# A change to a kernel

A Trainium2 kernel in raw Bass. Each change is traced through the code before it is run; then its result is given, and at the end why.

## The inputs

From the reference program:

~~~python
kernel_name = 'mk_seq_postln_d4_jaxref_r8_6eb67b'
~~~

The reference program's inputs, by name, type and shape:

~~~text
L0_attn_x: float32 [16, 256, 128]
L0_attn_Wq: float32 [128, 128]
L0_attn_bq: float32 [128]
L0_attn_Wk: float32 [128, 128]
L0_attn_bk: float32 [128]
L0_attn_Wv: float32 [128, 128]
L0_attn_bv: float32 [128]
L0_attn_Wo: float32 [128, 128]
L0_attn_bo: float32 [128]
L0_ffn_router_w: float32 [128, 8]
L0_ffn_w1: float32 [8, 128, 512]
L0_ffn_b1: float32 [8, 512]
L0_ffn_w2: float32 [8, 512, 128]
L0_ffn_b2: float32 [8, 128]
L1_attn_W: float32 [384, 128]
L1_attn_b: float32 [384]
L1_ffn_W_r: float32 [128, 128]
L1_ffn_W_k: float32 [128, 128]
L1_ffn_W_v: float32 [128, 128]
L1_ffn_mu_r: float32 [128]
L1_ffn_mu_k: float32 [128]
L2_attn_Wq: float32 [128, 128]
L2_attn_Wk: float32 [128, 128]
L2_attn_Wv: float32 [128, 128]
L2_attn_Wo: float32 [128, 128]
L2_ffn_W_r: float32 [128, 128]
L2_ffn_W_k: float32 [128, 128]
L2_ffn_W_v: float32 [128, 128]
L2_ffn_mu_r: float32 [128]
L2_ffn_mu_k: float32 [128]
L3_attn_W_q: float32 [128, 64]
L3_attn_W_k: float32 [128, 64]
L3_attn_W_v: float32 [128, 64]
L3_attn_W_o: float32 [64, 128]
L3_ffn_gate_w: float32 [16, 128]
L3_ffn_w1: float32 [16, 128, 512]
L3_ffn_w2: float32 [16, 512, 128]
~~~

## The kernel

This version passes the check below. Parts that the changes do not touch are left out, as marked.

~~~python
from contextlib import ExitStack
import numpy as np
import concourse.bass as bass
from concourse import mybir
P = 128
D = 128
SEQS = 16
S = 256
TILES = SEQS * S // P
HEADS = 16
DH = D // HEADS
SLOTS = 4
EPS = 1e-5
E0 = 8
F = 512
FC = F // P
CAP0 = SEQS * S
ROOM0 = CAP0 + S
GROUPS0 = 2 * SEQS + E0 - 1
# ... lines 20 to 25 stand in the diff
U32 = mybir.dt.uint32
ALU = mybir.AluOpType
ACT = mybir.ActivationFunctionType
AX = mybir.AxisListType
# ... lines 30 to 33 left out
class Seq:
    def __init__(self, n, slot, least, turn):
        self.n, self.slot, self.least, self.turn = n, slot, least, turn
    def back(self, k):
        return self.n - (k if isinstance(self.n, int) else min(k, self.least))
def sweep(eng, lags, step, n=SEQS, lead=0):
    def peeled(s):
        step(lambda k: Seq(s - k, (s - k) % SLOTS, s - k, (s - k) // SLOTS) if 0 <= s - k < n else None)
    first = lags - 1 + lead
    full = n - first
    for s in range(first):
        peeled(s)
    with eng.Fori(0, full // SLOTS) as i:
        for c in range(SLOTS):
            s0 = first + c
            step(lambda k: Seq(SLOTS * i + (s0 - k), (s0 - k) % SLOTS, s0 - k,
                               i + (s0 - k) // SLOTS))
    for s in range(first + full // SLOTS * SLOTS, n + lags - 1):
        peeled(s)
# ... lines 53 to 56 left out
        self.res, self.res_sb = slots("res", [P, 2, D]), sem("res_sb" + name)
# ... lines 58 to 64 left out
def wait(eng, sem, n):
    if isinstance(n, int) and n <= 0:
        return
    eng.wait_ge(sem, n)
def wait_apart(eng, sem, n, passed):
    wait(eng, sem, n)
    eng.sem_inc(passed, 1)
def post_norm_stack(nc, x, mats, cols, rows, router0, pack0,
                    w_l3, wo_l3, gate, pack3, out):
    with ExitStack() as ctx:
        def sb(name, shape, dt=F32, at=ctx):
            return at.enter_context(nc.sbuf_tensor(name, shape, dt))
        def sem(name):
            return ctx.enter_context(nc.semaphore(name))
        xg = sb("xg", [P, TILES, D])
# ... lines 80 to 83 left out
        ident = sb("ident", [P, P])
        ident16 = sb("ident16", [P, P], BF16)
        ones = sb("ones", [P, P])
        upto = sb("upto", [P, 2, P])
        hide_k = sb("hide_k", [P, P], BF16)
# ... lines 89 to 101 stand in the diff
        LD = 64
        rw0 = sb("rw0", [P, E0])
        rw3 = sb("rw3", [P, E3])
        wl = sb("wl", [P, 3, LD])
        wo = sb("wo", [P, D])
        iota_e = sb("iota_e", [P, EM])
        iota_g = sb("iota_g", [P, NG])
        base0 = sb("base0", [P, 2, E0])
        base3 = sb("base3", [P, 2, E3])
# ... lines 111 to 117 stand in the diff
        lg = [sb(f"lg{i}", [P, 2, EM]) for i in range(2)]
        top = [sb(f"top{i}", [P, 2, 8]) for i in range(2)]
        topi = [sb(f"topi{i}", [P, 2, 8], U32) for i in range(2)]
# ... lines 121 to 125 left out
        pick = [sb(f"pick{i}", [P, 2, 2, EM]) for i in range(2)]
        pl = [sb(f"pl{i}", [P, 4, 2]) for i in range(2)]
# ... lines 128 to 134 stand in the diff
        run = [sb(f"run{i}", [P, EM]) for i in range(2)]
        with ExitStack() as mem:
# ... lines 137 to 153 left out
        p0 = psum("p0", [P, 512])
# ... lines 155 to 158 left out
        passed = sem("passed")
        consts = sem("consts")
# ... lines 161 to 166 left out
        x_loaded = [sem(f"x_loaded{i}") for i in range(SLOTS)]
        xt_ps = sem("xt_ps")
# ... lines 169 to 198 left out
        CONSTS = 11
        cleared = sem("cleared")
        xr_loaded = [sem(f"xr_loaded{i}") for i in range(SLOTS)]
# ... lines 202 to 210 left out
        def load_x(sp, q, done, normed):
            if normed == "mixed":
                wait_apart(sp, mixed.ln_x, 2 * (q.n + 1), passed)
            else:
                if normed:
                    wait_apart(sp, ln_x, 2 * (normed - SEQS + q.n + 1), passed)
                else:
                    sp.wait_ge(x_first, 16)
# ... lines 219 to 229 stand in the diff
        def norm_stats(dve, q, done, of=None):
            of = of or every
            dve.wait_ge(of.res_sb, done + q.n + 1)
            for t in range(2):
                nc.vector.bn_stats(of.st[q.slot][:, t, :], of.res[q.slot][:, t, :]).then_inc(of.ln_st, 1)
            for t in range(2):
                wait_apart(dve, of.ln_st, 2 * (done + q.n) + 1 + t, passed)
                nc.vector.bn_aggr(of.mv[q.slot][:, t, :], of.st[q.slot][:, t, :]).then_inc(of.ln_mv, 1)
        def norm_rstd(pool, q, done, of=None):
            of = of or every
            wait_apart(pool, of.ln_mv, 2 * (done + q.n + 1), passed)
            nc.gpsimd.tensor_scalar(of.ve[q.slot][:, :, :], of.mv[q.slot][:, :, 1:2], EPS, None,
                                    ALU.add).then_inc(of.ln_ve, 1)
            pool.wait_ge(of.ln_ve, done + q.n + 1)
            nc.gpsimd.tensor_tensor(of.rstd[q.slot][:, :, :], of.ve[q.slot][:, :, :],
                                    half[:, :].unsqueeze(2), ALU.pow).then_inc(of.ln_rs, 1)
# ... lines 246 to 255 left out
        def heads_sync(sp, a, g, n, routed):
            def step(at):
# ... lines 258 to 264 left out
                if (q := at(1)):
# ... lines 266 to 268 left out
                    wait_apart(sp, to_scr, 16 * (a + q.n + 1), passed)
                    wait_apart(sp, ts_ps, 16 * (a + q.back(3)), passed)
                    sp.wait_ge(stack_zero, SLOTS * (2 if a == 0 else 3))
                    for first, n_rows in ((0, 24), (24, 16), (40, 8)):
                        src = scr[q.slot, 0:n_rows // DH, 0].rearrange("t (d h) k -> t d (h k)", h=HEADS)
                        sp.dma_start(qs[q.slot][first:first + n_rows, :, :].rearrange("r h k -> r (h k)"), src).then_inc(stacked[q.slot], 16)
                        src = scr[q.slot, 3 - n_rows // DH, 1].rearrange("(d h) k -> d (h k)", h=HEADS)
                        sp.dma_start(ks[q.slot][first:first + n_rows, :, :].rearrange("r h k -> r (h k)"),
                                     src.unsqueeze(0).to_broadcast([n_rows // DH, DH, HEADS * S])
                                     ).then_inc(stacked[q.slot], 16)
# ... lines 279 to 285 stand in the diff
                b, kt = j // 2, j % 2
                pe.wait_ge(stacked[q.slot], SPLITS * (a // SLOTS + q.turn + 1))
                pe.wait_ge(mrows[q.slot], 32 * (a // SLOTS + q.turn + 1))
# ... lines 289 to 335 left out
            def between(at, j, u):
# ... lines 337 to 371 left out
                if routed and (j, u) == (3, 0) and (q := at(5)):
# ... lines 373 to 376 left out
                    if at(4):
# ... lines 378 to 386 stand in the diff
                        if at(5):
                            pe.wait_ge(xrt_sb, at(5).n + 1)
                        ranks_tensor(pe, q, 0, E0, p0[:, S:S + 2 * E0])
                    if (q := at(5)):
# ... lines 391 to 394 left out
                        if at(4):
                            pe.wait_ge(res_sb, n_of(layer) + at(4).n + 1)
# ... lines 397 to 424 left out
            def step(at):
                for j in range(8):
                    for u in range(2):
                        if (q := at(2) if j >= T0 else at(3)):
                            scores_t(q, (j - T0) % 8, u)
                        if (q := at(1) if j >= M0 else at(2)):
                            scores_m(q, (j - M0) % 8, u)
                        between(at, j, u)
                    if (q := at(2) if j >= V0 else at(3)):
                        times_v(q, (j - V0) % 8)
# ... lines 435 to 579 left out
        def heads_pool(pool, a, n, layer, routed):
# ... lines 581 to 585 left out
            def step(at):
                if (q := at(4)):
# ... lines 588 to 594 stand in the diff
                    nc.gpsimd.tensor_tensor(rem[s][:, :, :], qk[s][:, :, :], parts[s][:, 0, :, :],
# ... lines 596 to 599 left out
                if layer == 0 and (q := at(3)):
# ... lines 601 to 603 left out
                    wait(pool, res_sb, q.back(3))
                    for t in range(2):
                        ins = nc.gpsimd.tensor_tensor(xb[q.slot][:, t:t + 1, :], xg[:, bass.ds(2 * q.n + t, 1), :],
# ... lines 607 to 613 stand in the diff
            kq = [sb(f"kq{i}", [P, 2, S], F32, mem) for i in range(2)]
# ... lines 615 to 660 left out
            def step(at):
                if (q := at(0)):
                    copy_xt(act, q, g)
                at = behind(at, 1)
                if (q := at(1)):
                    s = q.slot % 2
                    act.wait_ge(s1_nb, 2 * q.n + 2)
                    wait(act, y1_ps, q.back(1))
                    for t in range(2):
                        nc.scalar.activation(e1[s][:, t, :], (pt1, pm1)[s][:, t * S:t * S + S], ACT.Exp,
                                             bias=nb1[s][:, t:t + 1], scale=1.0 / D,
                                             accum_out=sum1[s][:, t:t + 1]).then_inc(e1_sb, 1)
                if (q := at(0)):
                    act.wait_ge(kq_ps, q.n + 1)
                    wait(act, s1_ps, q.back(1))
                    for i, b in enumerate(("bq1", "bk1")):
                        nc.scalar.activation(kq[q.slot % 2][:, i, :], p1[:, i * S:i * S + S], ACT.Identity,
                                             bias=col(b)).then_inc(kq_sb, 1)
            sweep(act, 6, step)
        def single_vector(dve, n):
# ... lines 681 to 749 left out
            def step(at):
                if (q := at(0)):
                    copy_xt(act, q, g)
                    act.wait_ge(xt_sb, g + q.n + 1)
                    wait(act, mix_sb, 2 * (a + q.back(1)))
                    for c in range(2):
                        nc.scalar.mul(before[q.slot % 2][:, c, :], xt[q.slot][:, 0:S],
                                      omu[:, 2 * layer - 2 + c:2 * layer - 1 + c]).then_inc(before_sb, 1)
                at = behind(at, 1)
                if (q := at(1)):
                    act.wait_ge(r_ps, a + q.n + 1)
                    nc.scalar.activation(rs[q.slot][:, :, :], p1[:, 0:S].rearrange("p (t d) -> p t d", t=2),
                                         ACT.Sigmoid).then_inc(r_sb, 1)
                    act.wait_ge(k_ps, a + q.n + 1)
                    wait(act, ka_sb, a + q.back(1))
                    nc.scalar.activation(kr[q.slot % 2][:, :], pt0[:, 0:S], ACT.Relu).then_inc(kr_sb, 1)
# ... lines 766 to 790 left out
            def step(at):
                at = behind(at, 1)
                if (q := at(1)):
                    s = q.slot % 2
                    pool.wait_ge(kr_sb, a + q.n + 1)
                    wait(pool, vf_ps, a + q.back(1))
                    nc.gpsimd.tensor_tensor(ka[s][:, :], kr[s][:, :], kr[s][:, :], ALU.mult).then_inc(ka_sb, 1)
                if (q := at(2)):
                    norm_rstd(pool, q, n)
            sweep(pool, 5, step)
        def norm_pool(pool, n, lags, lag):
            def step(at):
                if (q := at(lag)):
                    norm_rstd(pool, q, n)
# ... lines 805 to 901 left out
        def linear_vector(dve, n):
            def step(at):
# ... lines 904 to 941 left out
                if (q := at(2)):
# ... lines 943 to 947 left out
                    last.then_inc(res_sb, 1)
                    norm_stats(dve, q, n)
            sweep(dve, 5, step)
        def load_x_routed(sp, g, n, before, each):
            def step(at):
                if (q := at(0)):
                    wait_apart(sp, scattered[q.slot], before // SLOTS + each * q.turn, passed)
                    load_x(sp, q, g, n)
            sweep(sp, 3, step)
        def load_x_only(sp, lags, g, n):
            def step(at):
# ... lines 959 to 968 stand in the diff
        oh_sb, sel_sb, rank_ps, rank_sb, pick_sb, pl_sb = (sem(s) for s in (
# ... lines 970 to 972 left out
        zeroed = sem("zeroed")
        scattered = [sem(f"scattered{i}") for i in range(SLOTS)]
        def route_tensor(pe, a, g, E, rw):
            def step(at):
                if (q := at(0)):
                    wait(pe, xt_sb, g + q.n)
                    transpose_x(pe, q, g)
                if (q := at(1)):
                    ranks_tensor(pe, q, a, E, pt0)
                if (q := at(0)):
                    pe.wait_ge(xt_sb, g + q.n + 1)
                    wait(pe, lg_sb, a + q.n)
                    for t in range(2):
                        last = pe.matmul(p1[:, t * E:t * E + E], xt[q.slot][:, 1 + t * P:1 + t * P + P], rw[:, :],
                                         start=True, stop=True)
                    last.then_inc(lg_ps, 1)
            sweep(pe, 3, step)
        def route_scalar(act, a, g, E):
            def step(at):
                if (q := at(0)):
                    copy_xt(act, q, g)
                if (q := at(1)):
                    exp_gaps(act, q, a, E)
# ... lines 996 to 1030 left out
        def put(dve, q, a, E, choices, base, bank, part):
# ... lines 1032 to 1036 left out
            of_seq = bass.ds(2 * q.n, 2)
# ... lines 1038 to 1046 left out
            elif choices == 2:
                e2 = sm[s][:, 0, :]
                if part == 2:
# ... lines 1050 to 1052 left out
                    nc.vector.tensor_tensor(gs[s][:, :, 0:E], eg[s][:, :, 0:E], oh[s][:, 1, :, 0:E],
                                            ALU.mult).then_inc(wt_sb, 1)
                elif part == 3:
                    dve.wait_ge(rank_sb, k + 1)
                    for i in range(2):
                        nc.vector.tensor_tensor(pick[s][:, i, :, 0:E], oh[s][:, i, :, 0:E], rank[s][:, :, 0:E],
                                                ALU.mult).then_inc(pick_sb, 1)
                    dve.wait_ge(wt_sb, w0 + 1)
                    nc.vector.tensor_reduce(e2, gs[s][:, :, 0:E], AX.X, ALU.add).then_inc(wt_sb, 1)
                elif part == 4:
                    dve.wait_ge(pick_sb, 2 * (k + 1))
                    nc.vector.tensor_reduce(both, pick[s][:, :, :, 0:E], AX.X, ALU.add).then_inc(pl_sb, 1)
                    dve.wait_ge(wt_sb, w0 + 2)
                    nc.vector.tensor_scalar(sm[s][:, 1, :], e2, 1.0, None, ALU.add).then_inc(wt_sb, 1)
                elif part == 5:
# ... lines 1068 to 1075 stand in the diff
                    dve.wait_ge(wt_sb, w0 + 4)
                    nc.vector.tensor_tensor(weight[:, of_seq, 1:2], e2.unsqueeze(2), weight[:, of_seq, 0:1],
                                            ALU.mult).then_inc(wt_sb, 1)
            else:
                keep, lost, all_e, inv_e = (sm[s][:, i, :] for i in range(4))
                if part == 2:
                    dve.wait_ge(rank_ps, k + 1)
                    nc.vector.tensor_tensor(pick[s][:, 0, :, 0:E], oh[s][:, 0, :, 0:E], r,
                                            ALU.mult).then_inc(rank_sb, 1)
                    nc.vector.tensor_tensor(pick[s][:, 1, :, 0:E], oh[s][:, 0, :, 0:E], base[:, :, :],
                                            ALU.mult).then_inc(pick_sb, 1)
                    dve.wait_ge(eg_sb, k + 1)
                    nc.vector.tensor_reduce(all_e, eg[s][:, :, 0:E], AX.X, ALU.add).then_inc(wt_sb, 1)
                elif part == 3:
                    dve.wait_ge(rank_sb, k + 1)
                    dve.wait_ge(pick_sb, 2 * SEQS + q.n + 1)
                    nc.vector.tensor_reduce(both, pick[s][:, :, :, 0:E], AX.X, ALU.add).then_inc(pl_sb, 1)
                    dve.wait_ge(wt_sb, w0 + 1)
                    nc.vector.reciprocal(inv_e, all_e).then_inc(wt_sb, 1)
                elif part == 4:
                    dve.wait_ge(pl_sb, k + 1)
                    nc.vector.tensor_scalar(keep, pl[s][:, 0, :], float(CAP3), None, ALU.is_le).then_inc(wt_sb, 1)
                    nc.vector.scalar_tensor_tensor(pl[s][:, 2, :], pl[s][:, 0, :], float(CAP3), pl[s][:, 1, :],
                                                   ALU.min, ALU.add).then_inc(wt_sb, 1)
# ... lines 1100 to 1106 stand in the diff
                    dve.wait_ge(wt_sb, w0 + 6)
                    nc.vector.tensor_tensor(pl[s][:, 3, :], lost, keep, ALU.mult).then_inc(wt_sb, 1)
                elif part == 7:
                    dve.wait_ge(wt_sb, w0 + 7)
                    wait(dve, scattered[q.slot], 64 * (SEQS // SLOTS) + 32 * q.turn)
                    nc.vector.tensor_tensor(place[q.slot][:, 0, :], pl[s][:, 3, :], dump[:, of_seq],
                                            ALU.add).then_inc(place_sb, 1)
# ... lines 1114 to 1117 left out
            def step(at):
                for part in range(8):
                    if (q := at(0)):
                        choose(dve, q, a, E, choices, part)
                    if (q := at(1)):
                        put(dve, q, a, E, choices, base, pt0[:, 0:2 * E], part)
            sweep(dve, 3, step)
        def ranks_tensor(pe, q, a, E, bank):
            pe.wait_ge(sel_sb, a + q.n + 1)
            pe.wait_ge(seen_sb, a // SEQS + a + q.n + 1)
# ... lines 1128 to 1134 left out
        def exp_gaps(act, q, a, E):
# ... lines 1136 to 1153 stand in the diff
        up_i = sb("up_i", [P, E0], I32)
        grp_i = sb("grp_i", [P, E0], I32)
        grp = sb("grp", [P, E0])
        cum = sb("cum", [P, E0])
        past = sb("past", [P, NG, E0])
        spent = sb("spent", [P, NG, E0])
        g_e = sb("g_e", [P, NG])
        g_b = sb("g_b", [P, NG])
        g_j = sb("g_j", [P, NG])
# ... lines 1163 to 1173 stand in the diff
        def list_tensor(pe):
            pe.wait_ge(seen_sb, SEQS + 1)
            pe.wait_ge(lg_sb, SEQS)
            pe.matmul(p1[:, 0:E0], ones16[:, :], seen[0][:, 0:E0], start=True, stop=True).then_inc(count_ps, 1)
        def list_vector(dve):
            done = [0]
            def chain(ins):
                done[0] += 1
                ins.then_inc(list_sb, 1)
                dve.wait_ge(list_sb, done[0])
# ... lines 1184 to 1194 left out
            chain(v.tensor_tensor(spent[:, :, :], past[:, :, :], grp[:, :].unsqueeze(1).to_broadcast([P, NG, E0]),
                                  ALU.mult))
            chain(v.tensor_reduce(g_b[:, :], spent[:, :, :], AX.X, ALU.add))
            chain(v.tensor_tensor(g_j[:, :], iota_g[:, :], g_b[:, :], ALU.subtract))
            chain(v.tensor_scalar(g_o[:, :], g_j[:, :], float(S), None, ALU.mult))
            chain(v.scalar_tensor_tensor(g_b[:, :], g_e[:, :], float(ROOM0), g_o[:, :], ALU.mult, ALU.add))
            chain(v.tensor_copy(g_off[:, :], g_b[:, :]))
# ... lines 1202 to 1287 stand in the diff
                                  start=True, stop=True).then_inc(he_ps, 1)
                if (q := at(2)):
                    wait(pe, yt_sb, a + q.n)
# ... lines 1291 to 1295 left out
                if (q := at(3)):
                    pe.wait_ge(yt_sb, a + q.n + 1)
                    wait(pe, ye_sb, a + q.n)
# ... lines 1299 to 1302 left out
        def experts_scalar(act, a, T, n, biased):
            hb = [pt0, pt1, pm0, pm1]
            def step(at):
                if (q := at(1)):
                    wait(act, yt_ps, a + q.back(1))
                    for c in range(FC):
                        act.wait_ge(he_ps, 4 * (a + q.n) + c + 1)
                        nc.scalar.activation(he[q.slot % 2][:, c, 0:T], hb[c][:, 0:T], ACT.Gelu_apprx_tanh,
                                             bias=we[q.slot][:, B1_AT + c:B1_AT + c + 1] if biased else zero_col[:, :]
                                             ).then_inc(he_sb, 1)
# ... lines 1313 to 1323 stand in the diff
                    if biased:
                        nc.vector.tensor_scalar(yt[q.slot % 2][:, 0:T], po0[:, 0:T], we[q.slot][:, B2_AT:B2_AT + 1],
                                                None, ALU.add).then_inc(yt_sb, 1)
                    else:
# ... lines 1328 to 1376 stand in the diff
                            nc.vector.scalar_tensor_tensor(part[q.slot % 2][:, t:t + 1, :], yr[q.slot][:, t, 0:1, :],
                                                           wrow[q.slot][:, t, 0:1], src[:, t:t + 1, :],
                                                           ALU.mult, ALU.add).then_inc(part_sb, 1)
                        dve.wait_ge(part_sb, 2 * (q.n + 1))
                        src = part[q.slot % 2][:, :, :]
                    for t in range(2):
                        last = nc.vector.scalar_tensor_tensor(mixed.res[q.slot][:, t:t + 1, :],
                                                              yr[q.slot][:, t, choices - 1:choices, :],
                                                              wrow[q.slot][:, t, choices - 1:choices],
                                                              src[:, t:t + 1, :], ALU.mult, ALU.add)
                    last.then_inc(mixed.res_sb, 1)
# ... lines 1388 to 1400 stand in the diff
        @block.sync
        def _(sp):
            sp.dma_start(xg[:, 0:2 * FIRST, :], x[0:2 * FIRST].rearrange("t p d -> p t d")).then_inc(x_first, 16)
            sp.dma_start(wm[:, :, :], mats.rearrange("p (m d) -> p m d", d=D)).then_inc(w_in, 16)
            sp.dma_start(cv[:, :], cols).then_inc(w_in, 16)
            sp.dma_start(row1[:, :], rows).then_inc(w_in, 16)
# ... lines 1407 to 1411 left out
            sp.dma_start(xg[:, 2 * FIRST:, :], x[2 * FIRST:].rearrange("t p d -> p t d")).then_inc(x_in, 16)
# ... lines 1413 to 1424 stand in the diff
            load_x_only(sp, 4, 5 * N, 5 * N)
            load_x_routed(sp, 6 * N, 6 * N, 64 * N, 32)
            experts_sync(sp, NG, False)
            store_out(sp, N)
        @block.tensor
        def _(pe):
            pe.wait_ge(w_in, W_IN)
            pe.wait_ge(consts, CONSTS)
# ... lines 1433 to 1457 left out
        def _(dve):
            for i in range(SLOTS):
# ... lines 1460 to 1462 left out
                nc.vector.memset(ks[i][MAX_AT:MAX_AT + 3, :, :].rearrange("p h k -> p (h k)").bitcast(F32),
                                 float(np.uint32(0x3F803F80).view(np.float32))).then_inc(consts_v, 1)
            dve.wait_ge(w_in, W_IN)
            nc.vector.tensor_scalar(omu[:, :], cv[:, COLS.index("mr1"):COLS.index("mr1") + 4], -1.0, 1.0,
                                    ALU.mult, ALU.add).then_inc(consts_v, 1)
# ... lines 1468 to 1474 left out
            count_from_zero()
# ... lines 1476 to 1482 stand in the diff
            linear_vector(dve, 5 * N)
# ... lines 1484 to 1497 stand in the diff
            for t in (upto[:, 0, :], upto16[:, :]):
                g.affine_select(out=t, in_=t, compare_op=ALU.is_ge, fill=0.0, base=0,
                                pattern=[[1, P]], channel_multiplier=-1).then_inc(consts, 1)
            g.affine_select(out=hide_k[:, :], in_=hide_k[:, :], compare_op=ALU.is_ge, fill=HIDE, base=0,
                            pattern=[[1, P]], channel_multiplier=-1).then_inc(consts, 1)
            g.affine_select(out=hide_q[:, :], in_=hide_q[:, :], compare_op=ALU.is_ge, fill=HIDE, base=0,
                            pattern=[[-1, P]], channel_multiplier=1).then_inc(consts, 1)
            ig = {"allow_small_or_imprecise_dtypes": True}
            g.iota(iota_e[:, :], [[1, EM]], base=0, channel_multiplier=0, **ig).then_inc(consts, 1)
            g.iota(iota_g[:, :], [[1, NG]], base=0, channel_multiplier=0, **ig).then_inc(consts, 1)
# ... lines 1508 to 1521 stand in the diff
    import concourse.bacc as _bacc
# ... lines 1523 to 1566 left out
~~~

## The check

Each version is built for the chip and then run in the instruction-level simulator with its race detector on. The run must end, and the outputs must be finite and agree with the reference within bounds. A version can fail by a data race, a semaphore race, a deadlock, NaN or inf, wrong values, a read of memory that it has not written, or a refusal by the build. The simulator fills memory that was never written with NaN and refuses most reads of bytes that still belong to an earlier tile.

## Change 1, to the kernel above

~~~diff
--- before.py
+++ after.py
@@ -20,6 +20,8 @@
 E3 = 16
 CAP3 = 320
 HIDE = -1e30
+RW = D + 4
+SPARE = SLOTS * 4 * P
 F32 = mybir.dt.float32
 BF16 = mybir.dt.bfloat16
 I32 = mybir.dt.int32
@@ -89,13 +91,13 @@
         hide_q = sb("hide_q", [P, P], BF16)
         half = sb("half", [P, 2])
         omu = sb("omu", [P, 4])
-        xs = [sb(f"xs{i}", [P, 2, D]) for i in range(SLOTS)]
+        xs = [sb(f"xs{i}", [P, 2, RW]) for i in range(SLOTS)]
         xt = [sb(f"xt{i}", [P, 1 + S]) for i in range(SLOTS)]
         every = Norm(sb, sem, "")
         mixed = Norm(sb, sem, "_m")
         res, res_sb, ln_x = every.res, every.res_sb, every.ln_x
         zero_col = sb("zero_col", [P, 1])
-        xr = [sb(f"xr{i}", [P, 2, D]) for i in range(SLOTS)]
+        xr = [sb(f"xr{i}", [P, 2, 2, RW]) for i in range(SLOTS)]
         xrt = [sb(f"xrt{i}", [P, S]) for i in range(2)]
         EM = max(E0, E3)
         NG = GROUPS0 + 1
@@ -111,7 +113,7 @@
         dump = sb("dump", [P, TILES])
         upto16 = sb("upto16", [P, P], BF16)
         ones16 = sb("ones16", [P, P], BF16)
-        zt = sb("zt", [P, CAP3])
+        zt = sb("zt", [P, CAP3 * RW // P])
         STACK, MAX_AT = 48, 96
         ks = [sb(f"ks{i}", [MAX_AT + 3, HEADS, S], BF16) for i in range(SLOTS)]
         va = [sb(f"va{i}", [P, 2, HEADS, 32]) for i in range(SLOTS)]
@@ -128,7 +130,6 @@
         gap = [sb(f"gap{i}", [P, 2, EM]) for i in range(2)]
         eg = [sb(f"eg{i}", [P, 2, EM]) for i in range(2)]
         place = [sb(f"place{i}", [P, 2, 2], U32) for i in range(SLOTS)]
-        places = sb("places", [P, TILES, 2], U32)
         weight = sb("weight", [P, TILES, 2])
         sm = [sb(f"sm{i}", [P, 4, 2]) for i in range(2)]
         gs = [sb(f"gs{i}", [P, 2, EM]) for i in range(2)]
@@ -219,11 +220,11 @@
                     if not (isinstance(q.n, int) and q.n < FIRST):
                         sp.wait_ge(x_in, 16)
             wait_apart(sp, xt_ps, done + q.back(3), passed)
-            sp.dma_start(xs[q.slot][:, :, :], xg[:, bass.ds(2 * q.n, 2), :]).then_inc(x_loaded[q.slot], 16)
+            sp.dma_start(xs[q.slot][:, :, 0:D], xg[:, bass.ds(2 * q.n, 2), :]).then_inc(x_loaded[q.slot], 16)
         def transpose_x(pe, q, done):
             pe.wait_ge(x_loaded[q.slot], 16 * (done // SLOTS + q.turn + 1))
-            pe.transpose(p0[:, 0:P], xs[q.slot][:, 0, :], ident[:, :])
-            pe.transpose(p0[:, P:S], xs[q.slot][:, 1, :], ident[:, :]).then_inc(xt_ps, 1)
+            pe.transpose(p0[:, 0:P], xs[q.slot][:, 0, 0:D], ident[:, :])
+            pe.transpose(p0[:, P:S], xs[q.slot][:, 1, 0:D], ident[:, :]).then_inc(xt_ps, 1)
         def copy_xt(act, q, done):
             act.wait_ge(xt_ps, done + q.n + 1)
             nc.scalar.copy(xt[q.slot][:, 1:1 + S], p0[:, 0:S]).then_inc(xt_sb, 1)
@@ -279,7 +280,9 @@
                 if routed and (q := at(5)):
                     wait_apart(sp, ln_x, 2 * (n + q.n + 1), passed)
                     wait_apart(sp, scattered[q.slot], 64 * q.turn, passed)
-                    sp.dma_start(xr[q.slot][:, :, :], xg[:, bass.ds(2 * q.n, 2), :]).then_inc(xr_loaded[q.slot], 16)
+                    for c in range(2):
+                        sp.dma_start(xr[q.slot][:, c, :, 0:D], xg[:, bass.ds(2 * q.n, 2), :]
+                                     ).then_inc(xr_loaded[q.slot], 16)
             sweep(sp, 6, step, lead=SLOTS if routed else 0)
         def heads_tensor(pe, a, g, causal, layer, routed):
             def scores_t(q, j, u):
@@ -378,9 +381,9 @@
                         pe.wait_ge(ont_sb, a + at(4).n + 1)
                     if at(7):
                         pe.wait_ge(rank_sb, at(7).n + 1)
-                    pe.wait_ge(xr_loaded[q.slot], 16 * (q.turn + 1))
-                    for t in range(2):
-                        last = pe.transpose(p0[:, t * P:t * P + P], xr[q.slot][:, t, :], ident[:, :])
+                    pe.wait_ge(xr_loaded[q.slot], 32 * (q.turn + 1))
+                    for t in range(2):
+                        last = pe.transpose(p0[:, t * P:t * P + P], xr[q.slot][:, 0, t, 0:D], ident[:, :])
                     last.then_inc(xrt_ps, 1)
                 if routed and (j, u) == (4, 1):
                     if (q := at(6)):
@@ -588,7 +591,8 @@
                     norm_rstd(pool, q, n)
                 if routed and (q := at(7)):
                     wait_apart(pool, place_sb, q.n + 1, passed)
-                    scatter(pool, q, 0, xr, xs0)
+                    number(pool, q, 0, xr[q.slot][:, :, :, D:D + 1])
+                    scatter(pool, q, 0, xr[q.slot][:, 0], xs0)
                 if (q := at(0)):
                     s = q.slot % 2
                     pool.wait_ge(parts_act, 2 * (a + q.n) + 1)
@@ -607,7 +611,7 @@
                                                       row("bo0").unsqueeze(1), ALU.add)
                     ins.then_inc(xb_sb, 1)
                 if routed and (q := at(7)):
-                    scatter(pool, q, 1, xr, xs0)
+                    scatter(pool, q, 1, xr[q.slot][:, 1], xs0)
             sweep(pool, 8 if routed else 5, step)
         pt0, pt1, pm0, pm1, po0, po1 = (b[:, i, :] for b in (pt, pm, po) for i in range(2))
         with ExitStack() as mem:
@@ -959,10 +963,10 @@
                 if (q := at(0)):
                     load_x(sp, q, g, n)
             sweep(sp, lags, step)
-        xs0 = nc.dram_tensor("sorted0", (E0 * ROOM0 + 8 * S, D), F32).ap()
-        ys0 = nc.dram_tensor("result0", (NG * S, D), F32).ap()
-        xs3 = nc.dram_tensor("sorted3", (E3 * CAP3 + SEQS * S, D), F32).ap()
-        ys3 = nc.dram_tensor("result3", (E3 * CAP3, D), F32).ap()
+        xs0 = nc.dram_tensor("sorted0", (E0 * ROOM0 + 8 * S, RW), F32).ap()
+        yd0 = nc.dram_tensor("result0", (SPARE + 2 * SEQS * S, D), F32).ap()
+        xs3 = nc.dram_tensor("sorted3", (E3 * CAP3 + SEQS * S, RW), F32).ap()
+        yd3 = nc.dram_tensor("result3", (SPARE + SEQS * S, D), F32).ap()
         DUMP = E3 * CAP3
         lg_ps, lg_sb, seen_sb, top_sb, topi_sb, topf_sb = (sem(s) for s in (
             "lg_ps", "lg_sb", "seen_sb", "top_sb", "topi_sb", "topf_sb"))
@@ -1068,8 +1072,6 @@
                     dve.wait_ge(pl_sb, k + 1)
                     wait(dve, scattered[q.slot], 64 * q.turn)
                     nc.vector.tensor_copy(place[q.slot][:, :, :], pl[s][:, 0:2, :]).then_inc(place_sb, 1)
-                    nc.vector.tensor_copy(places[:, of_seq, :].rearrange("p t c -> p c t"),
-                                          pl[s][:, 0:2, :]).then_inc(places_sb, 1)
                     dve.wait_ge(wt_sb, w0 + 3)
                     nc.vector.reciprocal(weight[:, of_seq, 0:1], sm[s][:, 1, :].unsqueeze(2)).then_inc(wt_sb, 1)
                 elif part == 6:
@@ -1100,7 +1102,6 @@
                 elif part == 5:
                     dve.wait_ge(wt_sb, w0 + 4)
                     nc.vector.tensor_tensor(lost, pl[s][:, 2, :], dump[:, of_seq], ALU.subtract).then_inc(wt_sb, 1)
-                    nc.vector.tensor_copy(places[:, of_seq, 0:1], pl[s][:, 2, :].unsqueeze(2)).then_inc(places_sb, 1)
                     nc.vector.tensor_tensor(weight[:, of_seq, 0:1], inv_e.unsqueeze(2), keep.unsqueeze(2),
                                             ALU.mult).then_inc(wt_sb, 1)
                 elif part == 6:
@@ -1136,18 +1137,22 @@
             s = q.slot % 2
             act.wait_ge(gap_sb, 2 * (a + q.n + 1))
             nc.scalar.activation(eg[s][:, :, 0:E], gap[s][:, :, 0:E], ACT.Exp).then_inc(eg_sb, 1)
-        def scatter(pool, q, i, rows_of, rows):
+        numbered = sem("numbered")
+        def number(pool, q, a, ids):
+            nc.gpsimd.tensor_scalar(ids, ids, float(SLOTS * S), None, ALU.add).then_inc(numbered, 1)
+            wait_apart(pool, numbered, a + q.n + 1, passed)
+        def scatter(pool, q, i, tile, rows):
             for t in range(2):
                 pool.indirect_dma_start(
                     out=rows, out_offset=bass.IndirectOffsetOnAxis(ap=place[q.slot][:, i, t:t + 1], axis=0),
-                    in_=rows_of[q.slot][:, t, :], in_offset=None).then_inc(scattered[q.slot], 16)
-        sel2_sb, places_sb = sem("sel2_sb"), sem("places_sb")
-        def route_pool(pool, a, choices, rows):
+                    in_=tile[:, t, :], in_offset=None).then_inc(scattered[q.slot], 16)
+        sel2_sb = sem("sel2_sb")
+        def route_pool(pool, a, rows):
             def step(at):
                 if (q := at(2)):
                     wait_apart(pool, place_sb, a + q.n + 1, passed)
-                    for i in range(choices):
-                        scatter(pool, q, i, xs, rows)
+                    number(pool, q, a, xs[q.slot][:, :, D:D + 1])
+                    scatter(pool, q, 0, xs[q.slot], rows)
             sweep(pool, 3, step)
         count_f = sb("count_f", [P, E0])
         count_i = sb("count_i", [P, E0], I32)
@@ -1163,11 +1168,6 @@
         g_o = sb("g_o", [P, NG])
         g_exp = sb("g_exp", [P, NG], I32)
         g_off = sb("g_off", [P, NG], I32)
-        delta = sb("delta", [P, E0])
-        ends = sb("ends", [P, E0])
-        place_f = sb("place_f", [P, 2 * TILES])
-        shift = sb("shift", [P, 2 * TILES, E0])
-        moved = sb("moved", [P, 2 * TILES])
         count_ps, list_sb = sem("count_ps"), sem("list_sb")
         tails = sem("tails")
         LIST = 16
@@ -1202,86 +1202,70 @@
             chain(v.tensor_scalar(g_j[:, :], g_e[:, :], float(E0 - 1), None, ALU.min))
             chain(v.tensor_copy(g_exp[:, :], g_j[:, :]))
             assert done[0] == LIST
-            chain(v.tensor_scalar(delta[:, :], grp[:, :], float(S), -float(ROOM0), ALU.mult, ALU.add))
-            chain(v.tensor_scalar(ends[:, :], iota_e[:, 0:E0], float(ROOM0), float(ROOM0), ALU.mult, ALU.add))
-            flat = places[:, :, :].rearrange("p t c -> p (t c)")
-            wide = [P, 2 * TILES, E0]
-            chain(v.tensor_copy(place_f[:, :], flat))
-            chain(v.tensor_tensor(shift[:, :, :], ends[:, :].unsqueeze(1).to_broadcast(wide),
-                                  place_f[:, :].unsqueeze(2).to_broadcast(wide), ALU.is_le))
-            chain(v.tensor_tensor(shift[:, :, :], shift[:, :, :], delta[:, :].unsqueeze(1).to_broadcast(wide), ALU.mult))
-            chain(v.tensor_reduce(moved[:, :], shift[:, :, :], AX.X, ALU.add))
-            chain(v.tensor_tensor(flat, place_f[:, :], moved[:, :], ALU.add))
         def list_sync(sp):
             sp.wait_ge(list_sb, 1)
             for e in range(E0):
                 c = sp.value_load(count_i[0:1, e:e + 1], min_val=0, max_val=CAP0)
                 sp.dma_start(xs0[bass.ds(c + e * ROOM0, S), :].rearrange("(p r) d -> p (r d)", p=P),
-                             zt[:, 0:2 * D]).then_inc(tails, 16)
+                             zt[:, 0:2 * RW]).then_inc(tails, 16)
         W2_AT, B1_AT, B2_AT = F, F + FC * D, F + FC * D + FC
         we = [sb(f"we{i}", [P, B2_AT + 1]) for i in range(SLOTS)]
-        xe = [sb(f"xe{i}", [P, 4, D]) for i in range(SLOTS)]
+        xe = [sb(f"xe{i}", [P, 4, RW]) for i in range(SLOTS)]
+        to_row = [sb(f"to_row{i}", [P, 4], U32) for i in range(SLOTS)]
+        to_row_sb = sem("to_row_sb")
+        spare = sb("spare", [P, SLOTS, 4])
         xet = [sb(f"xet{i}", [P, CAP3]) for i in range(2)]
         he = [sb(f"he{i}", [P, FC, CAP3]) for i in range(2)]
         yt = [sb(f"yt{i}", [P, CAP3]) for i in range(2)]
         ye = [sb(f"ye{i}", [P, 4, D]) for i in range(SLOTS)]
         xet_ps, xet_sb, he_ps, he_sb, yt_ps, yt_sb, ye_ps, ye_sb = (sem(s) for s in (
             "xet_ps", "xet_sb", "he_ps", "he_sb", "yt_ps", "yt_sb", "ye_ps", "ye_sb"))
-        rows_in_sb = [sem(f"rows_in_sb{i}") for i in range(SLOTS)]
-        weights_in = [sem(f"weights_in{i}") for i in range(SLOTS)]
+        grp_in = [sem(f"grp_in{i}") for i in range(SLOTS)]
         grp_out = [sem(f"grp_out{i}") for i in range(SLOTS)]
+        IN = 16 * 2
         def pieces(T):
             k = next(k for k in range(1, T) if T % k == 0 and T // k <= P)
             return k, T // k
         def experts_sync(sp, a, first):
+            if first:
+                sp.wait_ge(tails, 16 * E0)
+                sp.wait_ge(zeroed, 16)
+                sp.wait_ge(list_sb, LIST)
+                for s in scattered:
+                    sp.wait_ge(s, 64 * SEQS // SLOTS)
+            else:
+                for s in scattered:
+                    sp.wait_ge(s, (64 + 32) * SEQS // SLOTS)
+                sp.wait_ge(zeroed, 32)
             T = S if first else CAP3
             k, m = pieces(T)
-            rows_in, rows_out = (xs0, ys0) if first else (xs3, ys3)
+            rows_in = xs0 if first else xs3
             packed, width = (pack0, B2_AT + 1) if first else (pack3, B1_AT)
-            def load_weights(slot, e):
-                sp.dma_start(we[slot][:, 0:width], packed[bass.ds(e, 1)].rearrange("e p w -> p (e w)")
-                             ).then_inc(weights_in[slot], 16)
-            if first:
-                sp.wait_ge(list_sb, LIST)
-            else:
-                for i in range(SLOTS):
-                    load_weights(i, i)
-            for s in scattered:
-                sp.wait_ge(s, 64 * SEQS // SLOTS if first else (64 + 32) * SEQS // SLOTS)
-            if first:
-                sp.wait_ge(tails, 16 * E0)
-            sp.wait_ge(zeroed, 16 if first else 32)
             def step(at):
                 if (q := at(0)):
                     if first:
+                        e = sp.value_load(g_exp[0:1, bass.ds(q.n, 1)], min_val=0, max_val=E0 - 1)
                         r = sp.value_load(g_off[0:1, bass.ds(q.n, 1)], min_val=0, max_val=E0 * ROOM0 + 7 * S)
                     else:
-                        r = q.n * CAP3
-                    wait_apart(sp, xet_ps, a + q.back(3), passed)
+                        e, r = q.n, q.n * CAP3
+                    wait_apart(sp, yt_sb, a + q.back(3), passed)
                     sp.dma_start(xe[q.slot][0:m, 0:k, :], rows_in[bass.ds(r, T), :].rearrange("(p t) d -> p t d", t=k)
-                                 ).then_inc(rows_in_sb[q.slot], 16)
-                if (q := at(1)) and (first or not (isinstance(q.n, int) and q.n < SLOTS)):
-                    e = sp.value_load(g_exp[0:1, bass.ds(q.n, 1)], min_val=0, max_val=E0 - 1) if first else q.n
-                    wait_apart(sp, yt_sb, a + q.back(3), passed)
-                    load_weights(q.slot, e)
-                if (q := at(6)):
-                    wait_apart(sp, ye_sb, a + q.n + 1, passed)
-                    sp.dma_start(rows_out[bass.ds(q.n * T, T), :].rearrange("(p t) d -> p t d", t=k),
-                                 ye[q.slot][0:m, 0:k, :]).then_inc(grp_out[q.slot], 16)
-            sweep(sp, 7, step, NG if first else E3, lead=0 if first else SLOTS - 1)
+                                 ).then_inc(grp_in[q.slot], 16)
+                    sp.dma_start(we[q.slot][:, 0:width], packed[bass.ds(e, 1)].rearrange("e p w -> p (e w)")
+                                 ).then_inc(grp_in[q.slot], 16)
+            sweep(sp, 1, step, NG if first else E3, lead=SLOTS)
         def experts_tensor(pe, a, T, n):
             hb = [pt0, pt1, pm0, pm1]
             k, m = pieces(T)
             def step(at):
                 if (q := at(0)):
                     wait(pe, xet_sb, a + q.n)
-                    pe.wait_ge(rows_in_sb[q.slot], 16 * (a // SLOTS + q.turn + 1))
+                    pe.wait_ge(grp_in[q.slot], IN * (a // SLOTS + q.turn + 1))
                     for i in range(k):
-                        last = pe.transpose(p0[:, i * m:i * m + m], xe[q.slot][0:m, i, :], ident[0:m, 0:m])
+                        last = pe.transpose(p0[:, i * m:i * m + m], xe[q.slot][0:m, i, 0:D], ident[0:m, 0:m])
                     last.then_inc(xet_ps, 1)
                 if (q := at(1)):
                     pe.wait_ge(xet_sb, a + q.n + 1)
-                    pe.wait_ge(weights_in[q.slot], 16 * (a // SLOTS + q.turn + 1))
                     for c in range(FC):
                         wait(pe, he_sb, 4 * (a + q.back(1)) + c + 1)
                         pe.matmul(hb[c][:, 0:T], we[q.slot][:, c * P:c * P + P], xet[q.slot % 2][:, 0:T],
@@ -1313,11 +1297,15 @@
             sweep(act, 4, step, n)
         def experts_vector(dve, a, T, n, biased):
             k, m = pieces(T)
+            outs = 0 if a == 0 else OUTS0
             def step(at):
                 if (q := at(0)):
                     dve.wait_ge(xet_ps, a + q.n + 1)
                     wait(dve, he_ps, 4 * (a + q.back(1)))
                     nc.vector.tensor_copy(xet[q.slot % 2][:, 0:T], p0[:, 0:T]).then_inc(xet_sb, 1)
+                    wait(dve, grp_out[q.slot], outs + 16 * k * q.turn)
+                    nc.vector.tensor_tensor(to_row[q.slot][0:m, 0:k].unsqueeze(2), xe[q.slot][0:m, 0:k, D:D + 1],
+                                            spare[0:m, q.slot, 0:k].unsqueeze(2), ALU.max).then_inc(to_row_sb, 1)
                 if (q := at(2)):
                     dve.wait_ge(yt_ps, a + q.n + 1)
                     wait(dve, ye_ps, a + q.back(1))
@@ -1328,49 +1316,62 @@
                         nc.vector.tensor_copy(yt[q.slot % 2][:, 0:T], po0[:, 0:T]).then_inc(yt_sb, 1)
                 if (q := at(3)):
                     dve.wait_ge(ye_ps, a + q.n + 1)
-                    wait(dve, grp_out[q.slot], 16 * (a // SLOTS + q.turn))
+                    wait(dve, grp_out[q.slot], outs + 16 * k * q.turn)
                     nc.vector.tensor_copy(ye[q.slot][0:m, 0:k, :],
                                           po1[0:m, 0:k * D].rearrange("p (t d) -> p t d", t=k)).then_inc(ye_sb, 1)
             sweep(dve, 4, step, n, lead=0 if a else SLOTS)
-        at_row = [sb(f"at_row{i}", [P, 2, 2], U32) for i in range(SLOTS)]
         wrow = [sb(f"wrow{i}", [P, 2, 2]) for i in range(SLOTS)]
         yr = [sb(f"yr{i}", [P, 2, 2, D]) for i in range(SLOTS)]
         part = [sb(f"part{i}", [P, 2, D]) for i in range(2)]
-        row_at, wrow_sb, part_sb = (sem(s) for s in ("row_at", "wrow_sb", "part_sb"))
+        wrow_sb, part_sb = sem("wrow_sb"), sem("part_sb")
         gathered = [sem(f"gathered{i}") for i in range(SLOTS)]
-        def gather_pool(pool, a, choices, rows, outs_done, then=None):
+        OUTS0 = 16 * 2 * NG // SLOTS
+        OUTS3 = 16 * 4 * E3 // SLOTS
+        def experts_pool(pool, a, T, n, rows):
+            k, m = pieces(T)
+            if a:
+                pool.wait_ge(zeroed, 48)
+            def step(at):
+                if (q := at(3)):
+                    pool.wait_ge(to_row_sb, a + q.n + 1)
+                    wait_apart(pool, ye_sb, a + q.n + 1, passed)
+                    for i in range(k):
+                        pool.indirect_dma_start(
+                            out=rows, out_offset=bass.IndirectOffsetOnAxis(ap=to_row[q.slot][0:m, i:i + 1], axis=0),
+                            in_=ye[q.slot][0:m, i, :], in_offset=None).then_inc(grp_out[q.slot], 16)
+            sweep(pool, 4, step, n, lead=0 if a else SLOTS)
+        def combine_sync(sp, a, choices, rows, outs_done, lags, then):
             for s in grp_out:
-                pool.wait_ge(s, outs_done // SLOTS)
+                sp.wait_ge(s, outs_done)
+            def step(at):
+                if (q := at(0)):
+                    wait_apart(sp, mixed.res_sb, a + q.back(3), passed)
+                    for c in range(choices):
+                        sp.dma_start(yr[q.slot][:, :, c, :],
+                                     rows[bass.ds(SPARE + c * SEQS * S + q.n * S, S), :].rearrange("(t p) d -> p t d", p=P)
+                                     ).then_inc(gathered[q.slot], 16)
+                then(at)
+            sweep(sp, lags, step)
+        def combine_pool(pool, a, then=None):
             def step(at):
                 if then:
                     then(behind(at, 6))
                 if (q := at(3)):
                     norm_rstd(pool, q, a, mixed)
-                if (q := at(1)):
-                    pool.wait_ge(row_at, a + q.n + 1)
-                    wait_apart(pool, mixed.res_sb, a + q.back(3), passed)
-                    for t in range(2):
-                        for i in range(choices):
-                            pool.indirect_dma_start(
-                                out=yr[q.slot][:, t, i, :], out_offset=None, in_=rows,
-                                in_offset=bass.IndirectOffsetOnAxis(ap=at_row[q.slot][:, t, i:i + 1], axis=0)
-                            ).then_inc(gathered[q.slot], 16)
             sweep(pool, 12 if then else 5, step)
-        def gather_vector(dve, a, choices, got, then=None):
+        def combine_vector(dve, a, choices, got, then=None):
             def step(at):
                 if then:
                     then(behind(at, 6))
                 if (q := at(4)):
                     norm_apply(dve, q, a, mixed)
                 if (q := at(0)):
-                    wait(dve, gathered[q.slot], got // SLOTS + 32 * choices * q.turn)
-                    nc.vector.tensor_copy(at_row[q.slot][:, :, 0:choices],
-                                          places[:, bass.ds(2 * q.n, 2), 0:choices]).then_inc(row_at, 1)
+                    wait(dve, mixed.res_sb, a + q.back(3))
                     nc.vector.tensor_copy(wrow[q.slot][:, :, 0:choices],
                                           weight[:, bass.ds(2 * q.n, 2), 0:choices]).then_inc(wrow_sb, 1)
                 if (q := at(2)):
                     dve.wait_ge(wrow_sb, a + q.n + 1)
-                    dve.wait_ge(gathered[q.slot], got // SLOTS + 32 * choices * (q.turn + 1))
+                    dve.wait_ge(gathered[q.slot], got // SLOTS + 16 * choices * (q.turn + 1))
                     src = xg[:, bass.ds(2 * q.n, 2), :]
                     if choices == 2:
                         for t in range(2):
@@ -1388,13 +1389,18 @@
                     norm_stats(dve, q, a, mixed)
             sweep(dve, 12 if then else 5, step)
         def store_out(sp, n):
-            def step(at):
-                if (q := at(4)):
+            def then(at):
+                if (q := at(6)):
                     sp.wait_ge(mixed.ln_x, 2 * (n + q.n + 1))
                     sp.dma_start(out[bass.ds(2 * q.n, 2)].rearrange("t p d -> p t d"),
                                  xg[:, bass.ds(2 * q.n, 2), :]).then_inc(out_done, 16)
-            sweep(sp, 5, step)
+            combine_sync(sp, n, 1, yd3, OUTS0 + OUTS3, 7, then)
             sp.wait_ge(out_done, 16 * SEQS)
+        def load_x_combined(sp, g):
+            def then(at):
+                if (q := at(4)):
+                    load_x(sp, q, g, "mixed")
+            combine_sync(sp, 0, 2, yd0, OUTS0, 5, then)
         N = SEQS
         CONSTS_V = 4 * SLOTS + 1
         block = ctx.enter_context(nc.Block())
@@ -1413,12 +1419,14 @@
             heads_sync(sp, 0, 0, 0, True)
             sp.wait_ge(consts, CONSTS)
             sp.dma_start(xs0[E0 * ROOM0:E0 * ROOM0 + 8 * S, :].rearrange("(e p r) d -> p e (r d)", p=P, e=8),
-                         zt[:, 0:2 * D].unsqueeze(1).to_broadcast([P, 8, 2 * D])).then_inc(zeroed, 16)
+                         zt[:, 0:2 * RW].unsqueeze(1).to_broadcast([P, 8, 2 * RW])).then_inc(zeroed, 16)
             list_sync(sp)
             experts_sync(sp, 0, True)
             sp.dma_start(xs3[0:E3 * CAP3, :].rearrange("n d -> (n d)").rearrange("(e p k) -> p e k", p=P, e=E3),
-                         zt[:, :].unsqueeze(1).to_broadcast([P, E3, CAP3])).then_inc(zeroed, 16)
-            load_x_only(sp, 4, N, "mixed")
+                         zt[:, :].unsqueeze(1).to_broadcast([P, E3, CAP3 * RW // P])).then_inc(zeroed, 16)
+            sp.dma_start(yd3[SPARE:SPARE + SEQS * S, :].rearrange("n d -> (n d)").rearrange("(e p k) -> p e k", p=P, e=SEQS),
+                         zt[:, 0:2 * D].unsqueeze(1).to_broadcast([P, SEQS, 2 * D])).then_inc(zeroed, 16)
+            load_x_combined(sp, N)
             load_x_only(sp, 4, 2 * N, 2 * N)
             heads_sync(sp, N, 3 * N, 3 * N, False)
             load_x_only(sp, 4, 4 * N, 4 * N)
@@ -1476,7 +1484,7 @@
             heads_vector(dve, 0, 0, False, 0, True)
             list_vector(dve)
             experts_vector(dve, 0, S, NG, True)
-            gather_vector(dve, 0, 2, 0, then=single_vector(dve, N))
+            combine_vector(dve, 0, 2, 0, then=single_vector(dve, N))
             mixing_vector(dve, 0, 2 * N, 2 * N, 1)
             heads_vector(dve, N, 3 * N, True, 2, False)
             mixing_vector(dve, N, 4 * N, 4 * N, 2)
@@ -1484,14 +1492,15 @@
             dve.wait_ge(wt_sb, 5 * N)
             route_vector(dve, N, E3, 1, base3)
             experts_vector(dve, NG, CAP3, E3, False)
-            gather_vector(dve, N, 1, 64 * N)
+            combine_vector(dve, N, 1, 32 * N)
         @block.gpsimd
         def _(pool):
             g = nc.gpsimd
             for t, v in ((ident, 0.0), (ones, 1.0), (upto, 1.0), (hide_k, 0.0), (hide_q, 0.0), (half, -0.5),
                          (zt, 0.0), (zero_col, 0.0), (ones16, 1.0), (upto16, 1.0), (ident16, 0.0)):
                 g.memset(t[tuple([slice(None)] * len(t.shape))], v).then_inc(cleared, 1)
-            pool.wait_ge(cleared, 11)
+            CLEARED = 11
+            pool.wait_ge(cleared, CLEARED)
             for t in (ident, ident16):
                 g.affine_select(out=t[:, :], in_=t[:, :], compare_op=ALU.not_equal, fill=1.0, base=0,
                                 pattern=[[-1, P]], channel_multiplier=1).then_inc(consts, 1)
@@ -1508,14 +1517,27 @@
             g.iota(dump[:, :], [[P, TILES]], base=DUMP, channel_multiplier=1, **ig).then_inc(consts, 1)
             g.iota(base0[:, :, :], [[0, 2], [ROOM0, E0]], base=-1, channel_multiplier=0, **ig).then_inc(consts, 1)
             g.iota(base3[:, :, :], [[0, 2], [CAP3, E3]], base=-1, channel_multiplier=0, **ig).then_inc(consts, 1)
+            for i in range(SLOTS):
+                g.memset(xr[i][:, :, :, D:], 0.0).then_inc(cleared, 1)
+                g.memset(xs[i][:, :, D:], 0.0).then_inc(cleared, 1)
+            pool.wait_ge(cleared, CLEARED + 2 * SLOTS)
+            for i in range(SLOTS):
+                g.iota(xr[i][:, :, :, D:D + 1], [[SEQS * S, 2], [P, 2], [0, 1]], base=SPARE + (i - SLOTS) * S,
+                       channel_multiplier=1, **ig).then_inc(consts, 1)
+                g.iota(xs[i][:, :, D:D + 1], [[P, 2], [0, 1]], base=SPARE + (i - SLOTS) * S,
+                       channel_multiplier=1, **ig).then_inc(consts, 1)
+            g.iota(spare[:, :, :], [[4 * P, SLOTS], [P, 4]], base=0, channel_multiplier=1, **ig).then_inc(consts, 1)
+            pool.wait_ge(consts, CONSTS + 2 * SLOTS + 1)
             heads_pool(pool, 0, 0, 0, True)
-            gather_pool(pool, 0, 2, ys0, 16 * NG, then=lambda at: (q := at(4)) and norm_rstd(pool, q, N))
+            experts_pool(pool, 0, S, NG, yd0)
+            combine_pool(pool, 0, then=lambda at: (q := at(4)) and norm_rstd(pool, q, N))
             mixing_pool(pool, 0, 2 * N)
             heads_pool(pool, N, 3 * N, 2, False)
             mixing_pool(pool, N, 4 * N)
             norm_pool(pool, 5 * N, 5, 3)
-            route_pool(pool, N, 1, xs3)
-            gather_pool(pool, N, 1, ys3, 16 * (NG + E3))
+            route_pool(pool, N, xs3)
+            experts_pool(pool, NG, CAP3, E3, yd3)
+            combine_pool(pool, N)
 _INS = ["x", "mats", "cols", "rows", "router0", "pack0", "w_l3", "wo_l3", "gate", "pack3"]
 def kernel(**inputs):
     import numpy as _np
~~~

### Trace

1. Hunks in order.
 - RW = 132 and SPARE = 2048 are added. `xs` and `xr` rows widen, and `xr` gains a choice axis. `zt` becomes 330 columns.
 - `places` goes. `load_x` and the transposes use columns `0:D`. `xr` is loaded by two DMAs and waited at 32 per turn.
 - `number` adds 1024 to the ids in column D, and `scatter` takes a tile.
 - DRAM `ys0`/`ys3` become `yd0`/`yd3`, indexed by token.
 - The `places` writes, the shift chain, `delta` and `at_row` go.
 - `experts_sync` loads rows and weights on `grp_in` and stores nothing. `experts_vector` makes `to_row`, and `experts_pool` scatters results.
 - `combine_*` replace the gathers. `yd3` is zeroed by a new DMA on `zeroed`. Pool setup gains memsets and iotas.

2. Space: `xr` +4352 B, `xs` +128, `xe` +256, `to_row` and `spare` +128, `zt` +40. Gone are `shift` 2048, `place_f` and `moved` 512, `places` 256, `delta` and `ends` 64, `at_row` 64. The net is near +2 KB per partition. The total cannot be formed from the printed lines.

3. Ids. The iota base for slot i is 2048 + (i-4)*256. Seq 0 adds 1024, giving 2048 + p + 128t. Seq 5 (slot 1, turn 1) gives 2048-768+2048 = 3328 = 2048 + 5*256. Seq 15 gives 2048 + 3840. Choice 1 adds 4096. The read `SPARE + c * SEQS * S + q.n * S` with `(t p)` matches.

4. Does `number` overwrite ids that an earlier scatter still reads? Before `place_sb` rises, the vector queue waits `scattered` at 64*turn (first router) or 256 + 32*turn (second). Pool waits `place_sb`, so the earlier turn has landed. The increment is followed by `wait_apart(pool, numbered, a + q.n + 1, passed)` before the DMA. With a = 0 and then a = 16 the counts run on.

5. Pad columns: `memset(xr[i][:, :, :, D:])` and the `xs` one come before the iotas, split by `cleared` at 11 + 8. The iotas bring `consts` to 11 + 9 = 20, and Pool waits 20. The earlier 11 are 2+2+2+2+1+1+1, all from Pool, ahead of the new ones. All 132 columns scattered are therefore written.

6. `xr`: two 16-increment DMAs per turn, both required by `32 * (q.turn + 1)`. The reload waits `scattered` at 64*turn. Pool reads after `place_sb`, downstream of the ranks of that transpose. This holds.

7. Row zeroing: `xs0` takes 8*128*2 rows of 132, with `zt[:, 0:264]`. Tails have the same width. `xs3` has 16*320*132/(128*16) = 330 columns. `yd3` has 4096*128/2048 = 256 = 2*D. All fit.

8. Destinations: a zero row gives max(0, spare) = p + 128i + 512*slot, at most 2047, below every token id. Rows of `yd0` each receive one write, since CAP0 drops nothing. Dropped tokens of the second router read the zeros of `yd3`. The same spare row is rewritten four groups later, after `grp_out` was waited. The max is on f32 inputs with a U32 output, and these values are exact in fp32.

9. `grp_out`: T = 256 gives k = 2, m = 128; T = 320 gives k = 4, m = 80. Per slot, 10 turns of 32 make OUTS0 = 320, and 4 turns of 64 make OUTS3 = 256. Group 4 waits 32 in slot 0, group 39 (turn 9) waits 288, and the second phase starts at 320. Group n's wait at step n needs group n-4's DMAs. Those follow `ye_sb` of n-4, made at vector step n-1, so there is no cycle.

10. `grp_in`: the load for n waits `yt_sb` at n-3, so groups up to n-4 are through. Their `to_row` reads precede that on the vector queue, as do the transposes and `we` reads through the chain to `yt_sb`. The second phase waits 32*(10 + turn + 1), which matches.

11. Combine: `gathered` rises 32 per turn for two choices, 128 per slot in all. `32 * N // SLOTS` = 128, then 16 per turn. The `yr` reload waits `mixed.res_sb` at a + n - 3, covering n-4. Sync step s waits `mixed.ln_x` of s-4, made in vector step s from gathers already issued and loads of s-6 issued at step s-2. No deadlock appears. `store_out` lags six and is looser.

12. `zeroed`. The increments are: `xs0` pad to 16, waited in the first `experts_sync` before the next issue. Then the `xs3` zeroing and the `yd3` zeroing are issued back to back on sync, each `.then_inc(zeroed, 16)`, with no wait between. The old code had only the first of these two.

13. Who waits? `experts_sync(sp, NG, False)` has `sp.wait_ge(zeroed, 32)` and `experts_pool` has `pool.wait_ge(zeroed, 48)`. The 48 needs both. The 32 is meant for the `xs3` fill, but were both fills still in flight there, from 16 it could be met by increments of both, such as 8 from each. The Trainium skill's DMA page, on why a DMA increments its semaphore by 16, says that two DMAs in flight sharing one semaphore let a lower wait pass before the first has landed.

14. Does something else order the `yd3` fill after the `xs3` fill, or retire both before the 32? Later sync waits include those on `grp_out`, `mixed.*`, `ln_x`, `to_scr` and `scattered`. None names `zeroed`, and the 48 wait is on Pool, not before the sync wait. The same skill page states that completion is not FIFO per issuing engine, so sharing the sync queue does not close it by itself. How `xs3` scatters are held behind its fill is not visible; lines 1114 to 1117 and others are left out. If the detector counts one queue's DMAs as ordered, this point would not be reported.

15. Weighing: values, slots and counts trace clean, and in time both fills finish long before the wait, so wrong numbers are unlikely. The one unclosed place is the threshold 32 on `zeroed`, if both fills can still be in flight there. The forecast is a semaphore race there, tempered by the doubt on how strictly same-queue DMAs are treated.

Verdict before the run: it fails with a semaphore race (chance of passing: 42 in 100).

### Result

The version read memory that it had not written, or went out of bounds.

~~~text
RuntimeError: Attempt to read data for sbuf tensor spare (id: 252) accessed memory that's potentially conflicting with
  - qs3 (line 78, 
~~~

## Trying a fix

The simulator refuses a read of `spare` because its bytes potentially conflict with `qs3`; id 252 belongs to `spare`, line 78 to the entry for `qs3`, and the message is cut there. The change adds `spare = sb("spare", [P, SLOTS, 4])` beside `xe`, after `with ExitStack() as mem:` has closed. The `qs` tiles likely live in that stack, so `spare` reuses their bytes. Pool fills it by iota before `heads_pool`, the heads then fill `qs3`, and `experts_vector` reads `spare` afterwards. It needs bytes held from setup onwards, so its allocation moves beside `zt`, ahead of `mem`. `to_row` is written only in the expert phase and may stay. Separately, step 13 doubted the 32 on `zeroed`. The wait becomes 48, counting both.

~~~diff
--- before.py
+++ after.py
@@ -115,4 +115,5 @@
         ones16 = sb("ones16", [P, P], BF16)
         zt = sb("zt", [P, CAP3 * RW // P])
+        spare = sb("spare", [P, SLOTS, 4])
         STACK, MAX_AT = 48, 96
         ks = [sb(f"ks{i}", [MAX_AT + 3, HEADS, S], BF16) for i in range(SLOTS)]
@@ -1214,5 +1215,4 @@
         to_row = [sb(f"to_row{i}", [P, 4], U32) for i in range(SLOTS)]
         to_row_sb = sem("to_row_sb")
-        spare = sb("spare", [P, SLOTS, 4])
         xet = [sb(f"xet{i}", [P, CAP3]) for i in range(2)]
         he = [sb(f"he{i}", [P, FC, CAP3]) for i in range(2)]
@@ -1237,5 +1237,5 @@
                 for s in scattered:
                     sp.wait_ge(s, (64 + 32) * SEQS // SLOTS)
-                sp.wait_ge(zeroed, 32)
+                sp.wait_ge(zeroed, 48)
             T = S if first else CAP3
             k, m = pieces(T)
~~~

`spare` keeps its own bytes through the heads, so the iota values reach the max. It adds 64 bytes per partition under the heads' tiles, a total the printed lines cannot confirm. The wait for 48 counts every increment of `zeroed`, and both fills are issued earlier on sync, so it cannot deadlock. The first failure stopped the run early, so a race or wrong value in the scatters or the combine may still be hidden. A pass is likelier than not. Chance of passing: 70 in 100.

The patched version passed the check.

The run confirms the patched version as a whole, though not on a chip. Moving `spare` cures the overlap and keeps the change. That the `qs` tiles live in `mem` rests on left-out lines. No printed run reported the wait for 32, so the need for 48 is not shown.

## Why change 1 failed

The rule is that a table filled in setup needs bytes that no scoped buffer uses until its last read. It comes from the message and the scoped allocation in the code. Before the change no such table stood there: setup constants such as `zt` and `iota_g` are declared ahead of the stack, and `xe` is first written after the attention phase.

A chip would also lose the table (not run), if the overlap is with partitions 0 to 47 of the stacked rows: those words of `spare` would be attention data. The `ALU.max` would then give a wrong scatter row wherever such a word exceeds the token's row id. A smaller word would leave that token's row right, but for a padding row the word would itself choose the destination, which is a token's row once it reaches 2048.

For `zeroed`, an increment that a wait did not count is safe when ordered after that wait or after the increments it counted, or when the waiting engine already knows that it has landed. The `yd3` fill was ordered after neither, but before that wait sync had waited for full counts of later 16-engine DMAs on its own queue, such as `to_scr`, whose increments land after both fills; before the change one fill followed the first wait.

The trace in hindsight. No step asked where `spare` lives. Step 2 listed "`to_row` and `spare` +128" as bytes only and never set the place of allocation against the time of the first write. Step 5 accepted the setup iotas once `consts` reached 20, and step 8 used "p + 128i + 512*slot" as if the table survived to the expert phase.

The byte counts of step 2 recount correctly, but they add buffers from different lifetimes, so the net says little.

Step 12 holds; steps 13 and 14 left out what later full counts on the sync queue show. Step 15 was wrong to call the `zeroed` wait "the one unclosed place", and its forecast of a semaphore race was not what the run reported. The failing run does not settle that wait, and the patched version changed it together with `spare`, so neither shows whether the check would have reported it.

To carry over. When a change adds a table filled during setup and read in a late phase, check that no scoped group of buffers written in between shares its bytes, not only that its write is waited for. Allocating the table before such a group opens, as here, is one way to ensure it.
